# A change to a kernel

A Trainium2 kernel in raw Bass. Each change is traced through the code before it is run; then its result is given, and at the end why.

## The inputs

From the reference program:

~~~python
kernel_name = 'mk_seq_preln_d2_jaxref_r8_393f93'
~~~

The reference program's inputs, by name, type and shape:

~~~text
L0_attn_x: float32 [16, 512, 128]
L0_attn_w_dw: float32 [128, 3]
L0_attn_w_pw: float32 [128, 128]
L0_attn_w_qkv: float32 [384, 128]
L0_attn_w_o: float32 [128, 128]
L0_attn_w_gate: float32 [128, 128]
L0_attn_b_gate: float32 [128]
L0_attn_ln_g: float32 [128]
L0_attn_ln_b: float32 [128]
L0_attn_w_moe_gate: float32 [4, 128]
L0_attn_w1: float32 [4, 512, 128]
L0_attn_b1: float32 [4, 512]
L0_attn_w2: float32 [4, 128, 512]
L0_attn_b2: float32 [4, 128]
L0_ffn_gate_w: float32 [8, 128]
L0_ffn_expert_w1: float32 [8, 128, 256]
L0_ffn_expert_w2: float32 [8, 256, 128]
L0_ffn_ln_gamma: float32 [128]
L0_ffn_ln_beta: float32 [128]
L1_attn_Wq: float32 [128, 128]
L1_attn_Wk: float32 [128, 128]
L1_attn_Wv: float32 [128, 128]
L1_ffn_wr: float32 [128, 8]
L1_ffn_br: float32 [8]
L1_ffn_w1: float32 [8, 128, 512]
L1_ffn_b1: float32 [8, 512]
L1_ffn_w2: float32 [8, 512, 128]
L1_ffn_b2: float32 [8, 128]
~~~

## The kernel

This version passes the check below. Parts that the changes do not touch are left out, as marked.

~~~python
from contextlib import ExitStack
import numpy as np
import concourse.bass as bass
from concourse import mybir
F32 = mybir.dt.float32
F32R = mybir.dt.float32r
BF16 = mybir.dt.bfloat16
I32 = mybir.dt.int32
U32 = mybir.dt.uint32
ALU = mybir.AluOpType
ACT = mybir.ActivationFunctionType
AX = mybir.AxisListType
P = 128
BATCHES = 16
SEQ = 512
CT = SEQ // P
TOKENS = BATCHES * SEQ
TILES = TOKENS // P
HEADS, HD = 16, 8
MOE = 4
# ... lines 21 to 24 left out
COL_X, COL_TV, COL_ID = 128, 256, 257
SLOT = 256
# ... lines 27 to 54 left out
def program(nc, x, wsmall, consts, w1t, w2t, wr0, wr1, br2, out):
    rows_dram = [nc.dram_tensor(f"rows{i}", (ROWS, ROW), F32, kind="Internal").ap() for i in range(2)]
    mid_dram = nc.dram_tensor("mid", (TOKENS, P), F32, kind="Internal").ap()
    with ExitStack() as ctx:
        def sb(name, shape, dt=F32):
            return ctx.enter_context(nc.sbuf_tensor(name, shape, dt))
        X = sb("X", [P, TILES, P])
        W = sb("W", [P, NW])
        C = sb("C", [P, NCONST])
        before = sb("before", [P, P], BF16)
# ... lines 65 to 70 left out
        PS = ctx.enter_context(nc.psum_tensor("PS", [P, 8, 512], F32))
        def w(name):
            a, b = WCOLS[name]
            return W[:, a:b]
        def c(name):
            a, b = CCOLS[name]
            return C[:, a:b]
# ... lines 78 to 82 left out
        with ExitStack() as front, ExitStack() as sems:
            H = front.enter_context(nc.sbuf_tensor("H", [P, TOKENS], F32))
# ... lines 85 to 87 left out
            mixture(sems=sems, H=H, LG=LG, w1t=w1t, w2t=w2t, rows=rows_dram[0], scattered=scattered[0], **slots, **shared)
# ... lines 89 to 93 left out
def clear_semaphores(nc):
    nc.all_engine_barrier()
    used = sorted(nc.released_uncleared_semaphores)
    nc.gpsimd.sem_clear(range(used[0], used[-1] + 1))
    nc.all_engine_barrier()
def after_previous(eng, sem, b, per=1):
    if not (isinstance(b, int) and b == 0):
        eng.wait_ge(sem, b * per)
# ... lines 102 to 104 left out
def setup(nc, sems, wsmall, consts, W, C, X, w, c, PS, before, ones, minus_half, eps, scratch):
    with ExitStack() as ctx:
        sem = lambda n: sems.enter_context(nc.semaphore(n))
# ... lines 108 to 116 left out
        def _(dve):
# ... lines 118 to 122 left out
            nc.vector.tensor_copy(before[:, :], c("before"))
            dve.wait_ge(weights_in, 16)
            nc.vector.tensor_scalar(w("b_gate"), w("b_gate"), 0.5, None, ALU.mult)
            nc.vector.tensor_scalar(w("o"), w("o"), 0.5, None, ALU.mult).then_inc(made, 1)
def attention_front(nc, sems, X, w, c, PS, before, ones, minus_half, eps, scratch, H, LG, x):
    with ExitStack() as ctx:
        def sb(name, shape, dt=F32):
            return ctx.enter_context(nc.sbuf_tensor(name, shape, dt))
        def sem(name):
            return sems.enter_context(nc.semaphore("a_" + name))
        st = sb("st", [P, CT, 6])
# ... lines 134 to 144 stand in the diff
        ex = sb("ex", [P, 2, SEQ])
        qphi = sb("qphi", [P, 2, SEQ])
        kphi = sb("kphi", [P, 2, SEQ])
# ... lines 148 to 160 left out
        th = sb("th", [P, SEQ])
        x2T = sb("x2T", [P, SEQ])
        st2 = sb("st2", [P, CT, 6])
# ... lines 164 to 176 stand in the diff
        kT_psum = sem("kT_psum"); ktok_ready = sem("ktok_ready")
        q_stacked = sem("q_stacked"); k_stacked = sem("k_stacked")
        x1_copied = sem("x1_copied"); carried = sem("carried")
        kp_ready = sem("kp_ready"); prod_ready = sem("prod_ready")
        scores_psum = sem("scores_psum"); am_ready = sem("am_ready"); am_used = sem("am_used")
        state_psum = sem("state_psum"); state_ready = sem("state_ready")
        den_psum = sem("den_psum"); den_step = sem("den_step"); spread_ready = sem("spread_ready"); rdT_psum = sem("rdT_psum"); rdT_ready = sem("rdT_ready")
# ... lines 184 to 190 stand in the diff
        COPIES = 16 * 4
        def diagonal(t, u, tile):
            base = t[:, u, tile, 0, 0:1]
            ap = [list(base.ap[0]), [P + HD, 4], [4 * HD, 4], [1, HD]]
            return bass.AP(tensor=base.tensor, offset=base.offset, ap=ap)
        def tokens(t, b):
            return t[:, bass.ds(b * CT, CT), :]
        def since(b, n):
            return not isinstance(b, int) or b >= n
# ... lines 200 to 212 left out
        def _(sp):
            def load(b):
                after_previous(sp, x_in, b, 16)
                src = x[bass.ds(b, 1), :, :].rearrange("o (c p) d -> p (o c) d", p=P)
                sp.dma_start(X[:, bass.ds(b * CT, CT), :], src).then_inc(x_in, 16)
# ... lines 218 to 222 left out
            def steps(b, u, n, f, c_):
# ... lines 224 to 230 left out
        def _(pool):
            nc.gpsimd.memset(minus_one[:, :], -1.0).then_inc(act_const, 1)
            nc.gpsimd.memset(carrier[:, :], 0.0)
# ... lines 234 to 247 stand in the diff
                    nc.gpsimd.tensor_tensor(carrier[:, :], minus_half[:, :], minus_half[:, :], ALU.mult).then_inc(carried, 1)
                    nc.gpsimd.tensor_copy(x1c[:, :], x1T[:, u, :]).then_inc(x1_copied, 1)
                if f is not None:
                    pool.wait_ge(kp_ready, f + 1)
# ... lines 252 to 258 stand in the diff
                        pool.wait_ge(gate_psum, c_ + 1)
                    nc.gpsimd.tensor_tensor(delta[:, 1 - u, 1:], x1T[:, 1 - u, 1:], x1T[:, 1 - u, 0:SEQ - 1],
                                            ALU.subtract).then_inc(delta_ready, 1)
# ... lines 262 to 267 stand in the diff
                for t in range(CT):
# ... lines 269 to 276 stand in the diff
                if since(b, 2):
                    pe.wait_ge(am_ready, 16 * (b + (-1)) - 2 * (1 - n))
                nc.tensor.matmul(PS[:, 1 + 2 * n, :], w(name), x1T[:, u, :], start=True, stop=True)
                nc.tensor.matmul(PS[:, 2 + 2 * n, :], w(name + "s"), x1T[:, u, :],
                                 start=True, stop=True).then_inc(qk_psum, 1)
            def values(b, u):
                for t in range(CT):
                    mm = nc.tensor.matmul(PS[:, 0, t * P:(t + 1) * P], x1T[:, u, t * P:(t + 1) * P],
                                          w("v"), start=True, stop=True)
                mm.then_inc(v_psum, 1)
            def turn_k(b, u):
                pe.wait_ge(phi_ready, 2 * b + 2)
                for t in range(CT - 1):
                    mm = nc.tensor.transpose(PS[:, 6, (t + 1) * P:(t + 2) * P], kphi[:, u, t * P:(t + 1) * P], ident)
                mm.then_inc(kT_psum, 1)
            def scores(b, u, t, f):
                if t:
                    pe.wait_ge(am_ready, 16 * b + 4 * t)
                else:
                    if f is not None:
                        pe.wait_ge(qk_read, 2 * f + 2)
                    else:
                        after_previous(pe, am_ready, b, 16)
# ... lines 300 to 316 left out
            def weigh(b, u, t):
                if t == 0:
                    after_previous(pe, attn_ready, b)
                else:
                    pe.wait_ge(state_ready, 3 * b + t)
                    nc.tensor.matmul(PS[:, 5, t * P:(t + 1) * P], state[:, t - 1, :],
                                     qphi[:, u, t * P:(t + 1) * P], start=True, stop=False, skip_group_check=True)
                for j in range(4):
                    pe.wait_ge(am_ready, 16 * b + 4 * t + j + 1)
                    for g in range(4):
                        mm = nc.tensor.matmul(PS[32 * g:32 * g + 32, 5, t * P:(t + 1) * P],
                                              vm[:, u, t, j, 32 * g:32 * g + 32],
                                              am[:, j, g * P:(g + 1) * P],
                                              start=(t == 0 and j == 0), stop=(j == 3), skip_group_check=True)
                    mm.then_inc(am_used, 1)
# ... lines 332 to 338 left out
            def turn_spread(b):
                pe.wait_ge(spread_ready, b + 1)
                after_previous(pe, lg_ready, b)
                for t in range(CT):
                    mm = nc.tensor.transpose(PS[:, 7, t * P:(t + 1) * P], spread[:, t * P:(t + 1) * P], ident)
                mm.then_inc(rdT_psum, 1)
            def gate(b, u):
                pe.wait_ge(rdT_ready, b + 1)
                pe.wait_ge(delta_ready, b + 1)
# ... lines 348 to 352 left out
            def turn_x2(b):
                pe.wait_ge(x2_step, 2 * b + 2)
                for t in range(CT):
                    mm = nc.tensor.transpose(PS[:, 7, t * P:(t + 1) * P], x2T[:, t * P:(t + 1) * P], ident)
# ... lines 357 to 378 stand in the diff
                    gate(c_, 1 - u)
                if b is not None:
                    scores(b, u, 0, f)
                if c_ is not None:
                    project_out(c_)
                if f is not None:
                    values(f, 1 - u)
                if b is not None:
                    update_state(b, u, 0)
# ... lines 388 to 397 stand in the diff
                    scores(b, u, 2, f)
                if n is not None:
                    pointwise(n)
                if b is not None:
                    update_state(b, u, 2)
                    weigh(b, u, 2)
# ... lines 404 to 412 stand in the diff
            nc.scalar.preload_act_table(ACT.Exp)
            act.wait_ge(act_const, 1)
# ... lines 415 to 424 stand in the diff
                    act.wait_ge(am_used, 16 * (b + (-1)))
                nc.scalar.activation(vt[:, u, :, :].rearrange("p c d -> p (c d)"), PS[:, 0, :], ACT.Copy)
                for t in range(CT):
                    src = PS[:, 0, t * P:(t + 1) * P].rearrange("p (g j m) -> p j g m", j=4, m=HD)
                    ins = nc.scalar.activation(diagonal(vm, u, t), src, ACT.Copy)
                ins.then_inc(v_ready, 1)
            def exps(b, n):
                act.wait_ge(rot_step, 6 * b + 3 * n + 3)
                nc.scalar.activation(ex[:, n, :], rot[:, n, 0, :], ACT.Exp, bias=minus_one[:, 0:1]).then_inc(exp_ready, 1)
            def copy_k(b):
                act.wait_ge(kT_psum, b + 1)
                nc.scalar.activation(ktok[:, :, :].rearrange("p c d -> p (c d)"), PS[:, 6, P:CT * P],
                                     ACT.Copy).then_inc(ktok_ready, 1)
            def spread_out(b):
                act.wait_ge(den_step, 2 * b + 2)
                nc.scalar.activation(spread[:, :].rearrange("p (h m) -> p h m", m=HD),
                                     den[:, 1, :].unsqueeze(2).to_broadcast([P, CT * HEADS, HD]),
                                     ACT.Copy).then_inc(spread_ready, 1)
            def copy_rdT(b):
                act.wait_ge(rdT_psum, b + 1)
                nc.scalar.activation(rdT[:, :], PS[:, 7, :], ACT.Copy).then_inc(rdT_ready, 1)
            def gate_tanh(b):
                act.wait_ge(gate_psum, b + 1)
# ... lines 448 to 455 stand in the diff
                                     ACT.Copy).then_inc(lg_ready, 1)
            def steps(b, u, n, f, c_):
                if b is not None:
                    copy_k(b)
                if c_ is not None:
                    gate_tanh(c_)
# ... lines 462 to 473 stand in the diff
                    copy_rdT(b)
            stages(act, steps)
        @block.vector
        def _(dve):
            def stats(b):
                dve.wait_ge(x_in, 16 * b + 16)
                for t in range(CT):
                    xt = X[:, bass.ds(b * CT + t, 1), :].rearrange("p o d -> p (o d)")
                    nc.vector.bn_stats(st[:, t, :], xt).then_inc(ln1, 1)
                wait_apart(dve, nc, ln1, CT * b + CT, scratch)
# ... lines 484 to 507 stand in the diff
                nc.vector.tensor_tensor(rot[:, n, 0, :], PS[:, 1 + 2 * n, :], c("cos"), ALU.mult).then_inc(rot_step, 1)
                nc.vector.tensor_tensor(rot[:, n, 1, :], PS[:, 2 + 2 * n, :], c("sin"), ALU.mult).then_inc(qk_read, 1)
            def rotated(b, n):
                dve.wait_ge(rot_step, 6 * b + 3 * n + 1)
                dve.wait_ge(qk_read, 2 * b + n + 1)
                nc.vector.scalar_tensor_tensor(rot[:, n, 0, :], rot[:, n, 0, :], 1.0, rot[:, n, 1, :],
                                               ALU.add, ALU.add).then_inc(rot_step, 2)
            def phi(b, u, n, dst):
                dve.wait_ge(exp_ready, 2 * b + n + 1)
                after_previous(dve, (q_stacked, k_stacked)[n], b, COPIES)
                nc.vector.scalar_tensor_tensor(dst[:, u, :], ex[:, n, :], 1.0, rot[:, n, 0, :], ALU.min,
                                               ALU.max).then_inc(phi_ready, 1)
            def prefix(b, u):
                dve.wait_ge(phi_ready, 2 * b + 2)
                after_previous(dve, prod_ready, b)
                nc.vector.tensor_tensor_scan(kp[:, :], kphi[:, u, :], kphi[:, u, :], 0.0,
                                             ALU.add, ALU.max).then_inc(kp_ready, 1)
            def mask_state(b, t):
                dve.wait_ge(state_psum, 3 * b + t + 1)
                nc.vector.tensor_tensor(state[:, t, :], PS[:, 6, 0:P], c("block"), ALU.mult).then_inc(state_ready, 1)
            def invert(b):
                dve.wait_ge(den_psum, b + 1)
                nc.vector.tensor_scalar(den[:, 0, :], PS[:, 6, P:P + CT * HEADS], 1e-6, None, ALU.add).then_inc(den_step, 1)
                dve.wait_ge(den_step, 2 * b + 1)
                nc.vector.reciprocal(den[:, 1, :], den[:, 0, :]).then_inc(den_step, 1)
            def mask_scores(b, t):
                for j in range(4):
# ... lines 535 to 537 left out
                    else:
                        after_previous(dve, am_used, b, 16)
                    nc.vector.tensor_tensor(am[:, j, :].rearrange("p (g q) -> p g q", g=4),
                                            PS[:, 1 + j, :].rearrange("p (g q) -> p g q", g=4),
                                            c("tri").unsqueeze(1).to_broadcast([P, 4, P]), ALU.mult).then_inc(am_ready, 1)
            def divide(b):
                dve.wait_ge(am_used, 16 * b + 16)
                dve.wait_ge(rdT_ready, b + 1)
                nc.vector.tensor_tensor(attn[:, :], PS[:, 5, :], rdT[:, :], ALU.mult).then_inc(attn_ready, 1)
            def close(b):
                dve.wait_ge(wo_psum, b + 1)
                dve.wait_ge(th_ready, b + 1)
                nc.vector.scalar_tensor_tensor(x2T[:, :], th[:, :], 1.0, PS[:, 7, :], ALU.add, ALU.mult).then_inc(x2_step, 1)
                dve.wait_ge(x2_step, 2 * b + 1)
                dve.wait_ge(x1_copied, b + 1)
                nc.vector.tensor_tensor(x2T[:, :], x2T[:, :], x1c[:, :], ALU.add).then_inc(x2_step, 1)
            def stats2(b):
                dve.wait_ge(x2_psum, b + 1)
                for t in range(CT):
                    nc.vector.bn_stats(st2[:, t, :], PS[:, 7, t * P:(t + 1) * P]).then_inc(ln2, 1)
                wait_apart(dve, nc, ln2, CT * b + CT, scratch)
                for t in range(CT):
                    ins = nc.vector.bn_aggr(mv2[:, t, :], st2[:, t, :])
# ... lines 561 to 573 stand in the diff
                if f is not None:
                    rotate(f, 0)
                if c_ is not None:
                    divide(c_)
# ... lines 578 to 581 left out
                    phi(f, 1 - u, 0, qphi)
                if b is not None:
                    mask_scores(b, 0)
# ... lines 585 to 615 stand in the diff
        def sb(name, shape, dt=F32):
            return ctx.enter_context(nc.sbuf_tensor("m_" + name, shape, dt))
        def sem(name):
            return sems.enter_context(nc.semaphore("m_" + name))
# ... lines 620 to 624 left out
        HL = sb("HL", [P, 2, SEQ], F32R)
        gate = sb("gate", [P, TILES, MOE])
        top = sb("top", [P, TILES])
# ... lines 628 to 635 stand in the diff
        Sl = sb("Sl", [P, 4, SEQ], F32R)
        oe = raw2[:, 2 * SEQ:4 * SEQ].rearrange("p (u t) -> p u t", u=2)
        w1_in = sem("w1_in"); w2_in = sem("w2_in"); w_split = sem("w_split")
        parts = sem("parts")
        gate_step = sem("gate_step"); exp_done = sem("exp_done"); gates_ready = sem("gates_ready")
        gp_ready = sem("gp_ready"); gT_psum = sem("gT_psum"); gT_ready = sem("gT_ready")
# ... lines 642 to 646 left out
        ident = c("ident")
        N = MOE * MOE_CHUNKS
        routing = Routing(0, ctx, nc, sems, X, w, c, PS, before, ones, minus_half, eps, scratch, rows, slot_row, slot_expert,
# ... lines 650 to 702 left out
        def _(pe):
# ... lines 704 to 754 left out
            def one(b, v, p, r):
                for n in range(N):
                    if n == 0:
                        route(routing.pe_count, pe, r)
                    if b is not None:
                        up(b, v, n)
                        if n == 2:
                            if isinstance(b, int) and b == 0:
                                pe.wait_ge(w_split, 5)
# ... lines 764 to 777 left out
        def _(act):
# ... lines 779 to 782 left out
            def hidden(b, p, n):
                act.wait_ge(h_psum, N * b + n + 1)
                if not by_vector(n):
# ... lines 786 to 788 left out
                    nc.scalar.activation(Sh[:, n % 4, :], PS[:, n % 3, :], ACT.Silu, bias=w("b1")[:, n:n + 1]).then_inc(sh_ready, 1)
                if n >= 3:
                    act.wait_ge(sl_ready, N * b + n - 2)
                else:
                    after_previous(act, sl_ready, b, N)
                nc.scalar.activation(S[:, n % 3, :], PS[:, n % 3, :], ACT.Silu, bias=w("b1")[:, n:n + 1]).then_inc(s_ready, 1)
            def one(b, v, p, r):
                for n in range(N):
# ... lines 797 to 800 left out
                    if b is None:
                        continue
# ... lines 803 to 809 stand in the diff
                        two_before(act, oe_ready, b, e)
                        nc.scalar.activation(gb[:, e % 2, :], PS[:, 6, :], ACT.Copy).then_inc(gb_ready, 1)
# ... lines 812 to 818 stand in the diff
            dve.wait_ge(gate_step, 1)
            nc.vector.tensor_tensor(gate[:, :, :], lg, wide(top[:, :]), ALU.subtract).then_inc(gate_step, 1)
            dve.wait_ge(exp_done, 1)
            nc.vector.tensor_reduce(total[:, :], gate[:, :, :], AX.X, ALU.add).then_inc(gate_step, 1)
# ... lines 823 to 825 left out
            nc.vector.tensor_tensor(gate[:, :, :], gate[:, :, :], wide(top[:, :]), ALU.mult).then_inc(gate_step, 1)
# ... lines 827 to 829 left out
            nc.vector.tensor_tensor(gparts[:, :, MOE:], gate[:, :, :], gparts[:, :, 0:MOE], ALU.subtract).then_inc(gates_ready, 1)
            for k, (raw, hi, lo, arrived) in enumerate([(raw1, w1h, w1l, w1_in), (raw2, w2h, w2l, w2_in)]):
                dve.wait_ge(arrived, 16)
                nc.vector.tensor_copy(hi[:, :], raw[:, :]).then_inc(w_split, 1)
                dve.wait_ge(w_split, 2 * k + 2)
                nc.vector.tensor_tensor(lo[:, :], raw[:, :], hi[:, :].bitcast(F32), ALU.subtract).then_inc(w_split, 1)
            dve.wait_ge(gates_ready, 1)
            routing.dve_begin(dve)
            def split_rows(b, v):
                rows = H[:, bass.ds(b * SEQ, SEQ)]
                nc.vector.tensor_copy(HH[:, v, :], rows).then_inc(parts, 1)
                dve.wait_ge(parts, 2 * b + 1)
                nc.vector.tensor_tensor(HL[:, v, :], rows, HH[:, v, :].bitcast(F32), ALU.subtract).then_inc(parts, 1)
            split_rows(0, 0)
            beside = {7: routing.dve_statistics, 9: routing.dve_normalise, 14: routing.dve_pick}
            def gated(b, e):
# ... lines 846 to 848 left out
                nc.vector.scalar_tensor_tensor(oe[:, e % 2, :], PS[:, 3 + e % 2, :], w("b2")[:, e:e + 1],
                                               gb[:, e % 2, :], ALU.add, ALU.mult).then_inc(oe_ready, 1)
            def one(b, v, p, r):
                for n in range(N):
# ... lines 853 to 855 left out
                    if n == 7 and p is not None:
                        dve.wait_ge(back_psum, MOE * p + MOE)
                        xb = X[:, bass.ds(p * CT, CT), :]
                        nc.vector.tensor_tensor(xb, xb, PS[:, 7, :].rearrange("p (c d) -> p c d", c=CT), ALU.add).then_inc(x_ready, 1)
                    if n in beside:
                        route(beside[n], dve, p)
                    if b is not None:
                        if n == 0:
                            after_previous(dve, gT_psum, b)
# ... lines 865 to 883 left out
class Routing:
    def __init__(self, layer, ctx, nc, sems, X, w, c, PS, before, ones, minus_half, eps, scratch, rows, slot_row, slot_expert,
                 bank, scattered, x_ready):
        self.layer, self.nc, self.X, self.c, self.before, self.ones = layer, nc, X, c, before, ones
# ... lines 888 to 891 left out
        self.bias = w("br1")
        self.bank = PS[:, bank, :]
        def sb(name, shape, dt=F32):
            return ctx.enter_context(nc.sbuf_tensor(f"r{layer}_" + name, shape, dt))
        def sem(name):
            return sems.enter_context(nc.semaphore(f"r{layer}_" + name))
        self.st = sb("st", [P, CT, 6])
        self.mv = sb("mv", [P, CT, 2])
        self.ve = sb("ve", [P, CT])
        self.rstd = sb("rstd", [P, CT])
# ... lines 902 to 933 left out
        self.xn_ready = sem("xn_ready")
# ... lines 935 to 937 left out
        self.lg_psum = sem("lg_psum")
# ... lines 939 to 958 left out
    def dve_statistics(self, dve, b, u, turn):
        nc = self.nc
        wait_apart(dve, nc, self.x_ready, b + 1, self.scratch)
        for t in range(CT):
            xt = self.X[:, bass.ds(b * CT + t, 1), :].rearrange("p o d -> p (o d)")
            nc.vector.bn_stats(self.st[:, t, :], xt).then_inc(self.ln, 1)
        wait_apart(dve, nc, self.ln, CT * b + CT, self.scratch)
        for t in range(CT):
            ins = nc.vector.bn_aggr(self.mv[:, t, :], self.st[:, t, :])
        ins.then_inc(self.ln_stats, 1)
    def dve_normalise(self, dve, b, u, turn):
# ... lines 970 to 973 left out
        for t in range(CT):
            xt = self.X[:, bass.ds(b * CT + t, 1), :].rearrange("p o d -> p (o d)")
            ins = nc.vector.tensor_scalar(self.row[:, u, t, 0:P], xt, self.mv[:, t, 0:1], self.rstd[:, t:t + 1],
# ... lines 977 to 979 left out
    def dve_pick(self, dve, b, u, turn):
# ... lines 981 to 991 left out
        for t in range(CT):
            ins = nc.vector.max(self.top[:, t, :], self.lg[:, t, :])
        ins.then_inc(self.pick, 1)
        wait_apart(dve, nc, self.pick, picks * b + 1, self.scratch)
        for t in range(CT):
            ins = nc.vector.max_index(self.at[:, t, :], self.top[:, t, :], self.lg[:, t, :])
# ... lines 998 to 1004 left out
        for hot in (self.hot32, self.hot):
            ins = nc.vector.tensor_tensor(hot[:, :, :], self.c("iota").unsqueeze(1).to_broadcast(wide),
# ... lines 1007 to 1103 left out
            mm = nc.tensor.transpose(self.bank[:, t * P:(t + 1) * P], self.row[:, u, t, 0:P], self.c("ident"))
# ... lines 1105 to 1144 left out
def routed(layer, nc, sems, X, w, c, PS, before, ones, minus_half, eps, scratch, rows, weights, b2, dest, slot_row, slot_expert, stored):
    chunks = (2, 4)[layer]
    B1 = 2 * chunks * P
    with ExitStack() as ctx:
        def sb(name, shape, dt=F32):
            return ctx.enter_context(nc.sbuf_tensor(f"f{layer}_" + name, shape, dt))
        def sem(name):
            return sems.enter_context(nc.semaphore(f"f{layer}_" + name))
# ... lines 1153 to 1161 left out
        mv = sb("mv", [P, 2, 2, 2])
        ve = sb("ve", [P, 2, 2])
        rstd = sb("rstd", [P, 2, 2])
# ... lines 1165 to 1176 left out
        ident = c("ident")
# ... lines 1178 to 1186 left out
        def since(s, n):
            return not isinstance(s, int) or s >= n
# ... lines 1189 to 1203 left out
        def _(pool):
            nc.gpsimd.memset(one_row[:, :], 1.0).then_inc(one_made, 1)
            def inverse_deviation(s, v):
                pool.wait_ge(mv_ready, s + 1)
                nc.gpsimd.tensor_tensor(ve[:, v, :], mv[:, v, :, 1], eps[:, 0:2], ALU.add).then_inc(ve_done, 1)
                pool.wait_ge(ve_done, s + 1)
                nc.gpsimd.tensor_tensor(rstd[:, v, :], ve[:, v, :], minus_half[:, 0:2], ALU.pow).then_inc(rstd_ready, 1)
# ... lines 1211 to 1270 left out
        def _(act):
# ... lines 1272 to 1275 left out
            def gelu(s, u):
# ... lines 1277 to 1280 left out
                if layer:
                    for f in range(chunks):
                        bank, half = divmod(f, 2)
                        ins = nc.scalar.activation(hid[:, v, f, :], PS[:, 2 + 2 * v + bank, half * SLOT:(half + 1) * SLOT],
                                                   ACT.Gelu, bias=wt[:, u, B1 + f:B1 + f + 1])
                else:
                    ins = nc.scalar.activation(hid[:, v, :, :].rearrange("p f t -> p (f t)"), PS[:, 2 + 2 * v, :], ACT.Gelu)
                ins.then_inc(hid_ready, 1)
            def gate(s, u, turn):
# ... lines 1290 to 1293 left out
                for a in range(2):
                    ins = nc.scalar.activation(y[:, v, a, :], PS[:, 6 + v, a * P:(a + 1) * P], ACT.Copy,
                                               scale=row[:, u, a, COL_TV:COL_TV + 1])
# ... lines 1297 to 1308 left out
        def _(dve):
# ... lines 1310 to 1318 left out
            def statistics(s, u):
# ... lines 1320 to 1328 left out
                for a in range(2):
                    ins = nc.vector.bn_aggr(mv[:, v, a, :], st[:, v, a, :])
                ins.then_inc(mv_ready, 1)
            def close(s, u):
                v = u % 2
                dve.wait_ge(mv_ready, s + 1)
                for a in range(2):
                    ins = nc.vector.scalar_tensor_tensor(centred[:, v, a, :], y[:, v, a, :], mv[:, v, a, 0:1], w("gamma"),
# ... lines 1337 to 1341 left out
                for a in range(2):
                    ins = nc.vector.scalar_tensor_tensor(res[:, u, a, :], centred[:, v, a, :], rstd[:, v, a:a + 1],
# ... lines 1344 to 1356 left out
def softmax_attention(nc, sems, X, w, c, PS, before, ones, minus_half, eps, scratch, mid, rows, slot_row, slot_expert, scattered):
    with ExitStack() as ctx:
        def sb(name, shape, dt=F32):
            return ctx.enter_context(nc.sbuf_tensor("s_" + name, shape, dt))
        def sem(name):
            return sems.enter_context(nc.semaphore("s_" + name))
        qk = sb("qk", [P, P])
        st = sb("st", [P, CT, 6])
        mv = sb("mv", [P, CT, 2])
        ve = sb("ve", [P, CT])
        rstd = sb("rstd", [P, CT])
        xn = sb("xn", [P, CT, P])
# ... lines 1369 to 1378 left out
        xn_ready = sem("xn_ready"); xT_psum = sem("xT_psum"); xT_ready = sem("xT_ready")
# ... lines 1380 to 1384 left out
        ident = c("ident")
# ... lines 1386 to 1427 left out
        def _(pe):
            nc.tensor.matmul(PS[:, 1, 0:P], w("q1"), w("k1"), start=True, stop=True).then_inc(qk_psum, 1)
            def f(b, u):
# ... lines 1431 to 1436 left out
                def project():
                    pe.wait_ge(xT_ready, b + 1)
                    pe.wait_ge(qk_ready, 1)
                    after_previous(pe, y_ready, b)
                    nc.tensor.matmul(PS[:, 1, :], qk[:, :], xT[:, u, :], start=True, stop=True).then_inc(y_psum, 1)
                    for t in range(CT):
                        mm = nc.tensor.matmul(PS[:, 0, t * P:(t + 1) * P], xT[:, u, t * P:(t + 1) * P], w("v1"),
                                              start=True, stop=True)
                    mm.then_inc(v_psum, 1)
                return [transpose_xn, project]
            def a(b, u, nxt, sent):
# ... lines 1448 to 1464 left out
                def weigh(t):
                    pe.wait_ge(pT_ready, CT * b + t + 1)
                    if t == 0:
                        pe.wait_ge(v_ready, b + 1)
                        after_previous(pe, x_ready, b)
                    for m in range(CT):
                        mm = nc.tensor.matmul(PS[:, 6, t * P:(t + 1) * P], probT[:, t % 2, m * P:(m + 1) * P], v[:, u, m, :],
                                              start=(m == 0), stop=(m == CT - 1))
                    mm.then_inc(out_psum, 1)
# ... lines 1474 to 1537 left out
        def _(dve):
            dve.wait_ge(qk_psum, 1)
            nc.vector.tensor_copy(qk[:, :], PS[:, 1, 0:P]).then_inc(qk_ready, 1)
            def f(b, u):
                def stats():
# ... lines 1543 to 1546 left out
                    for t in range(CT):
                        ins = nc.vector.bn_aggr(mv[:, t, :], st[:, t, :])
                    ins.then_inc(ln_stats, 1)
                def normalise():
                    dve.wait_ge(rstd_ready, b + 1)
                    for t in range(CT):
                        xt = X[:, bass.ds(b * CT + t, 1), :].rearrange("p o d -> p (o d)")
                        ins = nc.vector.tensor_scalar(xn[:, t, :], xt, mv[:, t, 0:1], rstd[:, t:t + 1],
                                                      ALU.subtract, ALU.mult)
                    ins.then_inc(xn_ready, 1)
                return [stats, normalise]
            def a(b, u, nxt, sent):
# ... lines 1559 to 1579 left out
                def add_residual():
                    dve.wait_ge(inv_step, 2 * b + 2)
                    dve.wait_ge(out_psum, CT * b + CT)
                    for t in range(CT):
                        xt = X[:, bass.ds(b * CT + t, 1), :].rearrange("p o d -> p (o d)")
                        ins = nc.vector.scalar_tensor_tensor(xt, PS[:, 6, t * P:(t + 1) * P], inverse[:, 1, t:t + 1], xt,
# ... lines 1586 to 1609 left out
def _constants():
# ... lines 1611 to 1622 left out
    sel = np.zeros((P, MOE, P))
# ... lines 1624 to 1668 left out
~~~

## The check

Each version is built for the chip and then run in the instruction-level simulator with its race detector on. The run must end, and the outputs must be finite and agree with the reference within bounds. A version can fail by a data race, a semaphore race, a deadlock, NaN or inf, wrong values, a read of memory that it has not written, or a refusal by the build. The simulator fills memory that was never written with NaN and refuses most reads of bytes that still belong to an earlier tile.

## Change 1, to the kernel above

~~~diff
--- before.py
+++ after.py
@@ -134,11 +134,12 @@
         mv = sb("mv", [P, CT, 2])
         ve = sb("ve", [P, CT])
         rstd = sb("rstd", [P, CT])
+        shift = sb("shift", [P, CT])
         xn = sb("xn", [P, CT, P])
         carrier = sb("carrier", [P, CT])
         x1c = sb("x1c", [P, SEQ])
         xnT = sb("xnT", [P, SEQ + 2])
-        y = sb("y", [P, 2, SEQ])
+        taps = sb("taps", [P, 3, P])
         x1T = sb("x1T", [P, 2, SEQ])
         delta = sb("delta", [P, 2, SEQ])
         rot = sb("rot", [P, 2, 2, SEQ])
@@ -164,13 +165,14 @@
         mv2 = sb("mv2", [P, CT, 2])
         ve2 = sb("ve2", [P, CT])
         rstd2 = sb("rstd2", [P, CT])
+        shift2 = sb("shift2", [P, CT])
         z = sb("z", [P, CT, P])
         h = z[:, :, :].rearrange("p c d -> p (c d)")
-        minus_one = sb("minus_one", [P, 1])
+        minus_one = sb("minus_one", [P, CT]); negated = sb("negated", [P, CT])
         x_in = sem("x_in"); zeroed = sem("zeroed"); act_const = sem("act_const")
         ln1 = sem("ln1"); ln1_stats = sem("ln1_stats"); ve1_done = sem("ve1_done"); rstd1_ready = sem("rstd1_ready")
         xn_ready = sem("xn_ready"); xnT_psum = sem("xnT_psum"); xnT_ready = sem("xnT_ready")
-        conv = sem("conv"); pw_psum = sem("pw_psum"); x1_ready = sem("x1_ready")
+        taps_made = sem("taps_made"); pw_psum = sem("pw_psum"); x1_ready = sem("x1_ready")
         delta_ready = sem("delta_ready")
         qk_psum = sem("qk_psum"); qk_read = sem("qk_read"); rot_step = sem("rot_step"); exp_ready = sem("exp_ready")
         phi_ready = sem("phi_ready"); v_psum = sem("v_psum"); v_ready = sem("v_ready")
@@ -184,7 +186,7 @@
         num_psum = sem("num_psum"); attn_ready = sem("attn_ready"); gate_psum = sem("gate_psum")
         wo_psum = sem("wo_psum"); th_ready = sem("th_ready"); x2_step = sem("x2_step")
         x2_psum = sem("x2_psum"); ln2 = sem("ln2"); ln2_stats = sem("ln2_stats"); ve2_done = sem("ve2_done")
-        rstd2_ready = sem("rstd2_ready"); z_ready = sem("z_ready"); zT_psum = sem("zT_psum"); h_ready = sem("h_ready")
+        rstd2_ready = sem("rstd2_ready"); shift1_ready = sem("shift1_ready"); shift2_ready = sem("shift2_ready"); x_added = sem("x_added"); z_ready = sem("z_ready"); zT_psum = sem("zT_psum"); h_ready = sem("h_ready"); H_ready = sem("H_ready")
         lg_psum = sem("lg_psum"); lg_ready = sem("lg_ready")
         block = ctx.enter_context(nc.Block())
         ident = c("ident")
@@ -234,14 +236,17 @@
             nc.gpsimd.memset(xnT[:, 0:2], 0.0)
             nc.gpsimd.memset(delta[:, :, 0:1], 0.0)
             nc.gpsimd.memset(vm[:, :, :, :, :], 0.0).then_inc(zeroed, 1)
-            def inverse_deviation(b, stats_ready, mean_var, sums, done, result, ready):
+            def inverse_deviation(b, stats_ready, mean_var, sums, done, result, ready, offset, offset_ready):
                 pool.wait_ge(stats_ready, b + 1)
+                nc.gpsimd.tensor_tensor(negated[:, :], mean_var[:, :, 0], minus_one[:, :], ALU.mult)
                 nc.gpsimd.tensor_tensor(sums[:, :], mean_var[:, :, 1], eps[:, 0:CT], ALU.add).then_inc(done, 1)
                 pool.wait_ge(done, b + 1)
                 nc.gpsimd.tensor_tensor(result[:, :], sums[:, :], minus_half[:, :], ALU.pow).then_inc(ready, 1)
+                pool.wait_ge(ready, b + 1)
+                nc.gpsimd.tensor_tensor(offset[:, :], negated[:, :], result[:, :], ALU.mult).then_inc(offset_ready, 1)
             def steps(b, u, n, f, c_):
                 if n is not None:
-                    inverse_deviation(n, ln1_stats, mv, ve, ve1_done, rstd, rstd1_ready)
+                    inverse_deviation(n, ln1_stats, mv, ve, ve1_done, rstd, rstd1_ready, shift, shift1_ready)
                 if b is not None:
                     after_previous(pool, x2_step, b, 2)
                     after_previous(pool, carried, b)
@@ -252,7 +257,7 @@
                     after_previous(pool, den_psum, f)
                     nc.gpsimd.tensor_tensor(prod[:, :], qphi[:, 1 - u, :], kp[:, :], ALU.mult).then_inc(prod_ready, 1)
                 if c_ is not None:
-                    inverse_deviation(c_, ln2_stats, mv2, ve2, ve2_done, rstd2, rstd2_ready)
+                    inverse_deviation(c_, ln2_stats, mv2, ve2, ve2_done, rstd2, rstd2_ready, shift2, shift2_ready)
                 if f is not None:
                     pool.wait_ge(x1_ready, f + 1)
                     if c_ is not None:
@@ -262,6 +267,7 @@
             stages(pool, steps)
         @block.tensor
         def _(pe):
+            pe.wait_ge(taps_made, 1)
             def turn_xn(b):
                 pe.wait_ge(xn_ready, b + 1)
                 after_previous(pe, v_ready, b)
@@ -269,8 +275,10 @@
                     mm = nc.tensor.transpose(PS[:, 0, t * P:(t + 1) * P], xn[:, t, :], ident)
                 mm.then_inc(xnT_psum, 1)
             def pointwise(b):
-                pe.wait_ge(conv, 3 * b + 3)
-                nc.tensor.matmul(PS[:, 0, :], w("pw"), y[:, 0, :], start=True, stop=True).then_inc(pw_psum, 1)
+                pe.wait_ge(xnT_ready, b + 1)
+                for k in range(3):
+                    mm = nc.tensor.matmul(PS[:, 0, :], taps[:, k, :], xnT[:, k:k + SEQ], start=(k == 0), stop=(k == 2))
+                mm.then_inc(pw_psum, 1)
             def project(b, u, name, n):
                 pe.wait_ge(x1_ready, b + 1)
                 after_previous(pe, qk_read, b, 2)
@@ -357,22 +365,17 @@
                 mm.then_inc(x2_psum, 1)
             def turn_z(b):
                 pe.wait_ge(z_ready, b + 1)
+                pe.wait_ge(x_added, b + 1)
                 for t in range(CT):
                     mm = nc.tensor.transpose(PS[:, 7, t * P:(t + 1) * P], z[:, t, :], ident)
                 mm.then_inc(zT_psum, 1)
             def logits(b):
-                pe.wait_ge(h_ready, b + 1)
+                pe.wait_ge(H_ready, b + 1)
                 for t in range(CT):
                     mm = nc.tensor.matmul(PS[:, 7, t * MOE:(t + 1) * MOE], h[:, t * P:(t + 1) * P], w("moe_gate"),
                                           start=True, stop=True)
                 mm.then_inc(lg_psum, 1)
             def steps(b, u, n, f, c_):
-                if f is not None:
-                    project(f, 1 - u, "q", 0)
-                if c_ is not None:
-                    weigh(c_, 1 - u, 3)
-                if f is not None:
-                    project(f, 1 - u, "k", 1)
                 if b is not None:
                     turn_k(b, u)
                 if c_ is not None:
@@ -388,10 +391,10 @@
                     weigh(b, u, 0)
                     scores(b, u, 1, f)
                     denominators(b)
+                if n is not None:
+                    turn_xn(n)
                 if c_ is not None:
                     turn_x2(c_)
-                if n is not None:
-                    turn_xn(n)
                 if b is not None:
                     update_state(b, u, 1)
                     weigh(b, u, 1)
@@ -404,9 +407,15 @@
                     scores(b, u, 3, f)
                 if c_ is not None:
                     turn_z(c_)
+                if n is not None:
+                    project(n, u, "q", 0)
+                if c_ is not None:
                     logits(c_)
                 if b is not None:
+                    weigh(b, u, 3)
                     turn_spread(b)
+                if n is not None:
+                    project(n, u, "k", 1)
             stages(pe, steps)
         @block.scalar
         def _(act):
@@ -415,10 +424,28 @@
             act.wait_ge(zeroed, 1)
             def copy_xnT(b):
                 act.wait_ge(xnT_psum, b + 1)
-                after_previous(act, x1_ready, b)
+                after_previous(act, pw_psum, b)
                 nc.scalar.activation(xnT[:, 2:], PS[:, 0, :], ACT.Copy).then_inc(xnT_ready, 1)
-                act.wait_ge(xnT_ready, b + 1)
-                nc.scalar.activation(y[:, 0, :], xnT[:, 0:SEQ], ACT.Copy, scale=w("dw")[:, 0:1]).then_inc(conv, 1)
+            def normalise(b):
+                act.wait_ge(shift1_ready, b + 1)
+                after_previous(act, xnT_psum, b)
+                for t in range(CT):
+                    xt = X[:, bass.ds(b * CT + t, 1), :].rearrange("p o d -> p (o d)")
+                    ins = nc.scalar.activation(xn[:, t, :], xt, ACT.Identity, bias=shift[:, t:t + 1], scale=rstd[:, t:t + 1])
+                ins.then_inc(xn_ready, 1)
+            def copy_x1(b, u):
+                act.wait_ge(pw_psum, b + 1)
+                if since(b, 2):
+                    act.wait_ge(x1_copied, b + (-1))
+                    act.wait_ge(delta_ready, b + (-1))
+                nc.scalar.activation(x1T[:, u, :], PS[:, 0, :], ACT.Copy).then_inc(x1_ready, 1)
+            def normalise2(b):
+                act.wait_ge(shift2_ready, b + 1)
+                after_previous(act, lg_psum, b)
+                for t in range(CT):
+                    ins = nc.scalar.activation(z[:, t, :], PS[:, 7, t * P:(t + 1) * P], ACT.Identity,
+                                               bias=shift2[:, t:t + 1], scale=rstd2[:, t:t + 1])
+                ins.then_inc(z_ready, 1)
             def copy_v(b, u):
                 act.wait_ge(v_psum, b + 1)
                 if since(b, 2):
@@ -448,8 +475,9 @@
                 nc.scalar.activation(th[:, :], PS[:, 7, :], ACT.Tanh, bias=w("b_gate"), scale=0.5).then_inc(th_ready, 1)
             def scale_h(b):
                 act.wait_ge(zT_psum, b + 1)
-                nc.scalar.activation(H[:, bass.ds(b * SEQ, SEQ)], PS[:, 7, :], ACT.Identity, bias=w("ln_b"), scale=w("ln_g"))
                 nc.scalar.activation(h[:, :], PS[:, 7, :], ACT.Identity, bias=w("ln_b"), scale=w("ln_g")).then_inc(h_ready, 1)
+                nc.scalar.activation(H[:, bass.ds(b * SEQ, SEQ)], PS[:, 7, :], ACT.Identity, bias=w("ln_b"),
+                                     scale=w("ln_g")).then_inc(H_ready, 1)
             def copy_logits(b):
                 act.wait_ge(lg_psum, b + 1)
                 nc.scalar.activation(LG[:, bass.ds(b * (CT * MOE), CT * MOE)], PS[:, 7, 0:CT * MOE],
@@ -462,12 +490,18 @@
                 if f is not None:
                     exps(f, 0)
                     exps(f, 1)
+                if n is not None:
+                    normalise(n)
+                if f is not None:
                     copy_v(f, 1 - u)
+                if n is not None:
+                    copy_xnT(n)
                 if b is not None:
                     spread_out(b)
                 if n is not None:
-                    copy_xnT(n)
+                    copy_x1(n, u)
                 if c_ is not None:
+                    normalise2(c_)
                     scale_h(c_)
                     copy_logits(c_)
                 if b is not None:
@@ -484,24 +518,6 @@
                 for t in range(CT):
                     ins = nc.vector.bn_aggr(mv[:, t, :], st[:, t, :])
                 ins.then_inc(ln1_stats, 1)
-            def normalise(b):
-                dve.wait_ge(rstd1_ready, b + 1)
-                for t in range(CT):
-                    xt = X[:, bass.ds(b * CT + t, 1), :].rearrange("p o d -> p (o d)")
-                    ins = nc.vector.tensor_scalar(xn[:, t, :], xt, mv[:, t, 0:1], rstd[:, t:t + 1],
-                                                  ALU.subtract, ALU.mult)
-                ins.then_inc(xn_ready, 1)
-            def convolve(b):
-                for k in (1, 2):
-                    dve.wait_ge(conv, 3 * b + k)
-                    nc.vector.scalar_tensor_tensor(y[:, k % 2, :], xnT[:, k:k + SEQ], w("dw")[:, k:k + 1],
-                                                   y[:, 1 - k % 2, :], ALU.mult, ALU.add).then_inc(conv, 1)
-            def residual(b, u):
-                dve.wait_ge(pw_psum, b + 1)
-                if since(b, 2):
-                    dve.wait_ge(x1_copied, b + (-1))
-                    dve.wait_ge(delta_ready, b + (-1))
-                nc.vector.tensor_tensor(x1T[:, u, :], PS[:, 0, :], xnT[:, 2:], ALU.add).then_inc(x1_ready, 1)
             def rotate(b, n):
                 after_previous(dve, phi_ready, b, 2)
                 dve.wait_ge(qk_psum, 2 * b + n + 1)
@@ -561,13 +577,12 @@
                 ins.then_inc(ln2_stats, 1)
             def residual2(b):
                 nc.vector.tensor_tensor(tokens(X, b), tokens(X, b), PS[:, 7, :].rearrange("p (c d) -> p c d", c=CT),
-                                        ALU.add)
-            def normalise2(b):
-                dve.wait_ge(rstd2_ready, b + 1)
-                for t in range(CT):
-                    ins = nc.vector.tensor_scalar(z[:, t, :], PS[:, 7, t * P:(t + 1) * P], mv2[:, t, 0:1],
-                                                  rstd2[:, t:t + 1], ALU.subtract, ALU.mult)
-                ins.then_inc(z_ready, 1)
+                                        ALU.add).then_inc(x_added, 1)
+            def make_taps():
+                for k in range(2):
+                    nc.vector.tensor_scalar(taps[:, k, :], w("pw"), w("dw")[:, k:k + 1], None, ALU.mult)
+                nc.vector.scalar_tensor_tensor(taps[:, 2, :], w("pw"), w("dw")[:, 2:3], ident, ALU.mult,
+                                               ALU.add).then_inc(taps_made, 1)
             def steps(b, u, n, f, c_):
                 if n is not None:
                     stats(n)
@@ -585,31 +600,23 @@
                     mask_state(b, 0)
                 if f is not None:
                     phi(f, 1 - u, 1, kphi)
-                    prefix(f, 1 - u)
                 if c_ is not None:
                     close(c_)
-                if n is not None:
-                    normalise(n)
                 if b is not None:
                     invert(b)
                     mask_scores(b, 1)
                     mask_state(b, 1)
                 if c_ is not None:
                     stats2(c_)
-                if n is not None:
-                    convolve(n)
-                if c_ is not None:
                     residual2(c_)
                 if b is not None:
                     mask_scores(b, 2)
-                if c_ is not None:
-                    normalise2(c_)
-                if b is not None:
                     mask_state(b, 2)
-                if n is not None:
-                    residual(n, u)
+                if f is not None:
+                    prefix(f, 1 - u)
                 if b is not None:
                     mask_scores(b, 3)
+            make_taps()
             stages(dve, steps)
 def mixture(nc, sems, X, w, c, PS, before, ones, minus_half, eps, scratch, H, LG, w1t, w2t, rows, slot_row, slot_expert, scattered):
     with ExitStack() as ctx:
@@ -628,8 +635,8 @@
         total = sb("total", [P, TILES])
         gparts = sb("gparts", [P, TILES, 2 * MOE])
         gp = sb("gp", [P, CT * 2 * MOE])
-        gT = sb("gT", [2 * MOE, SEQ], F32R)
-        selr = sb("selr", [2 * MOE, MOE * P], F32R)
+        gT = sb("gT", [P, SEQ], F32R)
+        selr = sb("selr", [P, MOE * P], F32R)
         gb = raw2[:, 0:2 * SEQ].rearrange("p (u t) -> p u t", u=2)
         S = sb("S", [P, 3, SEQ])
         Sh = sb("Sh", [P, 4, SEQ], F32R)
@@ -803,7 +810,7 @@
                     hidden(b, p, n)
                     if n == 2:
                         act.wait_ge(gT_psum, b + 1)
-                        nc.scalar.activation(gT[:, :], PS[0:2 * MOE, 6, :], ACT.Copy).then_inc(gT_ready, 1)
+                        nc.scalar.activation(gT[0:2 * MOE, :], PS[0:2 * MOE, 6, :], ACT.Copy).then_inc(gT_ready, 1)
                     if n - 1 in SPREAD:
                         e = SPREAD.index(n - 1)
                         act.wait_ge(gb_psum, MOE * b + e + 1)
@@ -812,7 +819,8 @@
             over_batches(act, one)
         @block.vector
         def _(dve):
-            nc.vector.tensor_copy(selr[:, :], c("sel")[0:2 * MOE, :]).then_inc(w_split, 1)
+            nc.vector.memset(gT[:, :].bitcast(F32), 0.0)
+            nc.vector.tensor_copy(selr[:, :], c("sel")).then_inc(w_split, 1)
             lg = LG[:, :].rearrange("p (t e) -> p t e", e=MOE)
             wide = lambda a: a.unsqueeze(2).to_broadcast([P, TILES, MOE])
             nc.vector.tensor_reduce(top[:, :], lg, AX.X, ALU.max).then_inc(gate_step, 1)
~~~

### Trace

1. The hunks, in diff order.
 - New SBUF `shift`; `y` [P,2,512] gives way to `taps` [P,3,128].
 - `shift2`, `negated`; `minus_one` widened to [P,CT]; semaphore `conv` replaced by `taps_made`.
 - New semaphores `shift1_ready`, `shift2_ready`, `x_added`, `H_ready`.
 - Pool `inverse_deviation`: now also reads the mean, writes `negated` and `offset`; both calls get more arguments.
 - PE: waits `taps_made`; `pointwise` becomes three accumulating matmuls into bank 0.
 - PE: `turn_z` waits `x_added`; `logits` waits `H_ready`; `project` goes to batch `n` at the end of the step, `weigh(b, u, 3)` into its own step, `turn_xn` earlier.
 - ACT: `normalise`, `copy_x1`, `normalise2` move here; `copy_xnT` waits `pw_psum`; `scale_h` is reordered.
 - DVE: `normalise`, `convolve`, `residual`, `normalise2` removed; `make_taps` added; `prefix` later.
 - Mixture: `gT` and `selr` get 128 partitions, with a memset and a full `sel` copy.

2. Space and operands. `y` took 4096 bytes per partition, `taps` takes 1536, and the small buffers add tens of bytes, so the front shrinks. `gT` and `selr` keep their free size, and fewer partitions reserve the same bytes anyway. `minus_one[:, 0:1]` remains a [P,1] bias. The Pool operands are all SBUF. This closes.

3. Algebra of the taps. Old: y[i,t] = sum_k dw[i,k]·xnT[i,t+k], then pw.T @ y + xnT[:, 2:]. New: `taps[:, k, :]` = pw[i,o]·dw[i,k] as lhsT, with `ident` added to tap 2, whose rhs is xnT[:, 2:514]. The result is the same. `start=(k == 0)` and `stop=(k == 2)` make one group in bank 0. The offset mean·(-1)·rstd with scale rstd also equals (x-mean)·rstd.

4. Bank 0 and `xnT`. `copy_xnT` reads bank 0 and increments `xnT_ready`; `pointwise` waits for it before writing. `copy_x1` waits `pw_psum`. Values for that batch come one step later, after `project` has waited `x1_ready`. `turn_xn(n)` waits `v_ready` >= n, satisfied by `copy_v(f)`, and ACT runs `normalise(n)` ahead of `copy_v(f)`, so no cycle. `copy_xnT` of the next batch waits `pw_psum`, now the last reader. The two zero columns are covered by ACT's `zeroed` wait. This closes.

5. Projections one step earlier. The callers' slots (u for b and n, 1-u for f and c_) with `since(b, 2)` give f = b+1, n = b+2, c_ = b-1. At b=0, n=2: q waits `am_ready` >= 16·1-2 = 14, which means j=0,1 of t=3 have left banks 1 and 2; k waits 16, for banks 3 and 4. `qk_read` >= 4 is met by `rotate(1, ..)` in the same DVE step. The next step's `scores(.., 0, f)` waits `qk_read` >= 2f+2 = 6 before it reuses the banks. `weigh(b, u, 3)` needs `state_ready` 3b+3 and `am_ready` up to 16b+16; DVE supplies them after `update_state(b, u, 2)` and `scores(b, u, 3, f)`, both already issued. This closes.

6. Can the late `prefix(f)` deadlock? Pool waits `kp_ready` before `inverse_deviation(c_)`, which `turn_z(c_)` needs through ACT. `prefix` stands behind `mask_state(b, 2)`, which waits `state_psum` 3b+3; PE issues `update_state(b, u, 2)` before `turn_z(c_)`. No cycle.

7. Bank 7: does ACT `normalise2` meet DVE `residual2`? With f present, `residual2` precedes `prefix(f)` on DVE, and Pool waits `kp_ready` before making `shift2`, so they are ordered. With f None, at b=15 and in the closing step, only `ln2_stats` from `stats2` precedes `shift2`, and `residual2` stands after `stats2`. ACT and DVE may read one bank together. The Trainium skill's PSUM page counts read against read as a collision. This stays a possible fault at the tail. Writes are safe, since `turn_z` waits `z_ready` and `x_added`.

8. The removed DVE `normalise` carried `dve.wait_ge(rstd1_ready, b + 1)`. What now keeps `mv`, a single buffer, from being overwritten by the next `stats` while Pool reads it? Middle step: DVE's `mask_state(b, 2)` needs `update_state(b, u, 2)`, issued on PE after `pointwise(n)`; that waits `xnT_ready`, hence `xnT_psum`, `xn_ready` and `shift1_ready`. So the next `stats` is ordered.

9. First trips: step n=0 has b, f, c_ None. DVE does only `stats(0)`: `ln1_stats` = 1. Pool then reads `mean_var[:, :, 0]` and `mean_var[:, :, 1]` of `mv`. The next step has n=1, f=0, b None; DVE starts with `stats(1)`: `dve.wait_ge(x_in, 32)`, four `bn_stats`, `wait_apart` on DVE's own `ln1`, then `bn_aggr(mv[:, t, :], ..)`. `load(1)` waits only `x_in` >= 16. No wait on `ve1_done`, `rstd1_ready` or `shift1_ready` stands between. Could the omitted part of SP's `steps` order it through work on batch 0? Anything downstream of `phi(0)` comes after `stats(1)` on DVE, which itself needs `load(1)`. In the old code `normalise(0)` waited `rstd1_ready` >= 1 in step n=0. So write-after-read on `mv` between DVE and Pool is unordered.

10. The same gap on `rstd` and `shift`. ACT `normalise(0)` reads both after `shift1_ready` >= 1. Pool's `inverse_deviation` for batch 1 waits `ln1_stats` >= 2, then writes `result` and `offset`, with no wait on `xn_ready`. `ln1_stats` = 2 comes from `stats(1)`, no longer behind any reader of batch 0. In the middle steps the chain of step 8 covers it; here b is None and nothing does. A second race.

11. Pool's `minus_one`: the memset increments `act_const`, but Pool itself waits only `ln1_stats` before the first `negated` product reads it. Each Pool core serves its own partitions in both instructions, so the stale-bytes warning about different cores does not apply. Whether the detector demands a wait is not settled. `negated` is read after a wait on a later Pool increment.

12. Mixture: `c("sel")` has P rows, from `np.zeros((P, MOE, P))`. The `gT` memset precedes DVE's later work that leads to `gT_psum`, which ACT waits for before writing rows 0 to 7. The matmul lines are left out.

13. Weighing. The arithmetic, the counts and the bank hand-overs hold. The earliest fault is in the pipeline's opening: `stats(1)` overwrites `mv` against Pool's reads of batch 0, followed by Pool's writes of `rstd` and `shift` against ACT's reads. DMA latency likely keeps the values right in time, but nothing orders the accesses, so a race report is expected ahead of the possible bank 7 conflict at the tail.

Verdict before the run: it fails with a data race (chance of passing: 17 in 100).

### Result

The version failed with a data race.

~~~text
RaceCondition: Single-core race (core 0)
READ(minus_one) without proper synchronization with prior op WRITE(minus_one) which is Pool instruction #5, but this READ is only synchronized with Pool instructions through #4.
Prior Instruction I-212 :  PL Memset out=[dt.float32@minus_one_set:[[4, 128], [1, 4]]] mode=Const constant=3212836864  update:S[a_act_const]++1
Current Instruction I-218 :  PL TensorTensor wait:S[a_ln1_stats]>=1 out=[dt.float32@negated_set:[[4, 128], [1, 4]]] in=[dt.float32@mv_set:[[8, 128], [2, 4]], dt.float32@minus_one_set:[[4, 128], [1, 4]]] op=AluOpType.mult 
~~~

## Trying a fix

Step 11 left this open: Pool memset I-212 (#5) writes `minus_one`, I-218 reads it synchronized only through #4; waiting on `act_const` supplies the order. Same missing-wait slip: steps 9 and 10 (`xn_ready`), step 7 (`x_added`), and shared `negated`, rewritten by the next call (`offset_ready`).

~~~diff
--- before.py
+++ after.py
@@ -237,4 +237,5 @@
             nc.gpsimd.memset(delta[:, :, 0:1], 0.0)
             nc.gpsimd.memset(vm[:, :, :, :, :], 0.0).then_inc(zeroed, 1)
+            pool.wait_ge(act_const, 1)
             def inverse_deviation(b, stats_ready, mean_var, sums, done, result, ready, offset, offset_ready):
                 pool.wait_ge(stats_ready, b + 1)
@@ -245,4 +246,5 @@
                 pool.wait_ge(ready, b + 1)
                 nc.gpsimd.tensor_tensor(offset[:, :], negated[:, :], result[:, :], ALU.mult).then_inc(offset_ready, 1)
+                pool.wait_ge(offset_ready, b + 1)
             def steps(b, u, n, f, c_):
                 if n is not None:
@@ -442,4 +444,5 @@
             def normalise2(b):
                 act.wait_ge(shift2_ready, b + 1)
+                act.wait_ge(x_added, b + 1)
                 after_previous(act, lg_psum, b)
                 for t in range(CT):
@@ -511,4 +514,5 @@
         def _(dve):
             def stats(b):
+                after_previous(dve, xn_ready, b)
                 dve.wait_ge(x_in, 16 * b + 16)
                 for t in range(CT):
~~~

The `act_const` wait orders the reported read. `xn_ready` >= b puts `stats(b)` behind the previous batch's Pool and ACT reads; `offset_ready` closes `negated`; `x_added` separates the bank 7 readers. Each awaited increment is issued without needing the waiter's later work, so no cycle is seen. No space is added. The left-out lines, including the mixture's matmuls on the widened `gT`, remain the main risk of a hidden second fault. Chance of passing: 70 in 100.

The patched version passed the check.

The run confirms that the patched waits together satisfy the checker; the patched version was not run on a chip. The `act_const` wait orders the reported pair. No run tested the `xn_ready`, `offset_ready` and `x_added` waits alone. `after_previous(dve, xn_ready, b)` stands above the `bn_stats` loop, so it also holds those reads behind ACT's `normalise` of the batch before, although `mv` is written only by `bn_aggr`. Where `b` is set, the chain of step 8 already gives that order, so the wait adds it only for `stats(1)` and `stats(2)`.

## Why change 1 failed

The deciding rule comes from the message: for the checker, program order on Pool does not cover a read-after-write. Before the change the printed reader was ACT's `exps`, behind `act.wait_ge(act_const, 1)`.

Both instructions start at the tile's first partition, so each Q7 core reads what it wrote itself. The Trainium skill's GPSIMD page gives the stale read for partitions that a different core wrote; here likely only the checker objects, and for this pair the `act_const` wait then only quiets the check.

The trace in hindsight. Step 11 found the reported pair and its missing wait, but left it as "not settled"; the forecast rested on another cause, the `mv`, `rstd` and `shift` overwrites of steps 9 and 10. Step 13 is false: "The earliest fault is in the pipeline's opening: `stats(1)` overwrites `mv`". The `minus_one` read occurs in batch 0, before that.

The first result settles step 11 only. The patched version adds waits for steps 7, 9 and 10 in the same run, so its pass does not show whether the check would have reported any of them. Step 9 rested partly on the omitted `steps` of SP.

To carry over. When a change makes Pool read a buffer that Pool itself wrote, check for a wait or an explicit drain before that read that covers the write, such as a wait on the write's own increment or on that of a later Pool compute instruction. Settle that pair before ranking races of later batches.
